# A change to a kernel

A Trainium2 kernel in raw Bass. Each change is traced through the code before it is run; then its result is given, and at the end why.

## The inputs

From the reference program:

~~~python
kernel_name = 'mk_flamingo_gated_d2_seqx_r4_fdd3f1'
~~~

The reference program's inputs, by name, type and shape:

~~~text
x: float32 [32, 128, 256]
ctx_1024: float32 [32, 128, 256]
mask_BxS2_ik0: int32 [32, 128]
g_xattn: float32 [2]
g_ffn: float32 [2]
L0_xattn_Wq: float32 [256, 256]
L0_xattn_bq: float32 [256]
L0_xattn_Wk: float32 [256, 256]
L0_xattn_bk: float32 [256]
L0_xattn_Wv: float32 [256, 256]
L0_xattn_bv: float32 [256]
L0_xattn_Wo: float32 [256, 256]
L0_xattn_bo: float32 [256]
L0_ffn_Wr: float32 [256, 8]
L0_ffn_br: float32 [8]
L0_ffn_W_up: float32 [4, 256, 682]
L0_ffn_b_up: float32 [4, 682]
L0_ffn_W_down: float32 [8, 682, 256]
L0_ffn_b_down: float32 [8, 256]
L1_xattn_w_sim: float32 [768]
L1_xattn_b_sim: float32 [1]
L1_xattn_W_qv: float32 [1024, 256]
L1_xattn_b_qv: float32 [256]
L1_ffn_wg: float32 [256, 8]
L1_ffn_W: float32 [8, 256, 256]
L1_ffn_b: float32 [8, 256]
~~~

## The kernel

This version passes the check below. Parts that the changes do not touch are left out, as marked.

~~~python
import numpy as np
import concourse.bass as bass
from concourse import mybir
from contextlib import ExitStack
F32 = mybir.dt.float32
BF16 = mybir.dt.bfloat16
I32 = mybir.dt.int32
ALU = mybir.AluOpType
ACT = mybir.ActivationFunctionType
AX = mybir.AxisListType
REDUCE_MAX = bass.bass_isa.ReduceOp.max
P = 128
BATCHES, SEQ, D = 32, 128, 256
# ... lines 14 to 17 left out
HALVES = D // P
# ... lines 19 to 39 left out
def setup(nc, S, T):
    with ExitStack() as ctx:
# ... lines 42 to 62 left out
        def _(pool):
            nc.gpsimd.memset(S["zero"][:], 0.0).then_inc(zeroed, 1)
            nc.gpsimd.memset(S["ident"][:], 0.0).then_inc(made, 1)
# ... lines 66 to 69 left out
            for m in (S["ident"], S["ident_b"]):
# ... lines 71 to 73 left out
        def _(dve):
            dve.wait_ge(loaded, 48)
            nc.vector.tensor_scalar(mask_add[:], mask_i[:], 0.0, MASKED, ALU.is_equal, ALU.mult).then_inc(masked, 1)
# ... lines 77 to 80 left out
def project_qkv(nc, S, T):
    with ExitStack() as ctx:
        sb = lambda n, s, d=F32: ctx.enter_context(nc.sbuf_tensor(n, s, d))
        sem = ctx.enter_context(Semaphores(nc)).new
        ident = S["ident"]
# ... lines 86 to 148 left out
        def _(pool):
            with pool.Fori(0, QUADS) as q:
                pool.wait_ge(moments_s, q + 1)
                nc.gpsimd.tensor_tensor(vareps[:], moments[:, :, 1], S["eps"][:], ALU.add).then_inc(vareps_s, 1)
# ... lines 153 to 155 left out
        def _(dve):
            def norm(q, par, n16, first):
# ... lines 158 to 168 left out
                for t in range(QUAD):
                    ins = nc.vector.tensor_scalar(xn[par][:, t, :], x_in[par][:, t, :], moments[:, t, 0:1], rstd[:, t:t + 1],
                                                  ALU.subtract, ALU.mult)
                ins.then_inc(xn_s, 1)
            def quad(q, par, first, fresh):
# ... lines 174 to 178 left out
                for h in range(HALVES):
                    dve.wait_ge(hi_s, 4 * q + (h + 1))
                    nc.vector.scalar_tensor_tensor(parts[par][:, 0, h, 1, :], ps_q[h][:], bias_qk[:, 0, h:h + 1],
                                                   parts[par][:, 0, h, 0, :], ALU.add, ALU.subtract).then_inc(lo_s, 1)
                for j in range(2):
# ... lines 184 to 186 left out
                    nc.vector.tensor_tensor(v_out[par][:, 2 * j:2 * j + 2, :], ps_v[j][:].rearrange("p (a d) -> p a d", a=2),
                                            bias_v[:], ALU.add).then_inc(v_s, 1)
                for h in range(HALVES):
                    dve.wait_ge(hi_s, 4 * q + (h + 3))
                    nc.vector.scalar_tensor_tensor(parts[par][:, 1, h, 1, :], ps_k[h][:], bias_qk[:, 1, h:h + 1],
                                                   parts[par][:, 1, h, 0, :], ALU.add, ALU.subtract).then_inc(lo_s, 1)
# ... lines 193 to 209 left out
        def _(act):
            def quad(q, par, first):
                for h in range(HALVES):
# ... lines 213 to 215 left out
                    nc.scalar.activation(xT[par][:, h, :], ps_x[h][:], ACT.Copy).then_inc(xt_s, 1)
# ... lines 217 to 233 left out
        def _(pe):
            def quad(q, par, n16, first):
# ... lines 236 to 238 left out
                for h in range(HALVES):
                    for t in range(QUAD):
                        ins = nc.tensor.transpose(ps_x[h][:, t * P:(t + 1) * P], xn[par][:, t, h * P:(h + 1) * P], ident[:])
# ... lines 242 to 245 left out
                for h in range(HALVES):
                    for t in range(QUAD):
                        ins = nc.tensor.transpose(ps_c[h][:, t * P:(t + 1) * P], c_in[par][:, t, h * P:(h + 1) * P], ident[:])
# ... lines 249 to 281 left out
    def plus(self, d):
        return Step(self.base, self.k + d)
    def count(self, per, extra):
        return self.base * (4 * per) + (self.k * per + extra)
    def dma(self, slots, per=1):
        return self.base * (4 // slots * 16 * per) + 16 * per * (self.k // slots + 1)
    def exists(self):
        return not isinstance(self.base, int) or 0 <= self.base * 4 + self.k < TILES
    def tile(self):
        return self.base * 4 + self.k
def wait(engine, semaphore, value):
    if not isinstance(value, int) or value > 0:
        engine.wait_ge(semaphore, value)
# ... lines 295 to 302 left out
def attention(nc, S, T):
    with ExitStack() as ctx:
        sb = lambda n, s, d=F32: ctx.enter_context(nc.sbuf_tensor(n, s, d))
        sem = ctx.enter_context(Semaphores(nc)).new
        ident, ident_b = S["ident"], S["ident_b"]
# ... lines 308 to 329 left out
        ps = [ctx.enter_context(nc.psum_tensor(f"pb{i}", [P, 512], F32)) for i in range(6)]
# ... lines 331 to 356 left out
        def _(sp):
# ... lines 358 to 362 left out
            def load_stacks(s):
                slot = s.k // 2 % 2
                wait(sp, st_ps, s.count(4, -8))
# ... lines 366 to 375 left out
            def load_tiles(s):
                slot = s.k % 2
                wait(sp, vw_s, s.count(1, -1))
                sp.dma_start(v_in[slot][:], v_t[:, bass.ds(s.tile(), 1), :].rearrange("p a d -> p (a d)")).then_inc(v_in_s[slot], 16)
                wait(sp, x1_s, s.count(1, -1))
# ... lines 381 to 401 left out
        def _(pool):
# ... lines 403 to 406 left out
            nc.gpsimd.tensor_scalar(bo[:], bo[:], S["tanh_g"][:, 0:1], None, ALU.mult).then_inc(thbo_s, 1)
# ... lines 408 to 412 left out
            def widen(s):
                slot = s.k % 2
                pool.wait_ge(v_in_s[slot], s.dma(2))
                wait(pool, ctx_ps, s.count(1, -1))
                nc.gpsimd.tensor_tensor(v_wide[slot][:, :, 0:HD], v_in[slot][:].rearrange("p (h d) -> p h d", h=HEADS),
                                        S["zero"][:, 0:D].rearrange("p (h d) -> p h d", h=HEADS), ALU.add).then_inc(vw_s, 1)
            def emit(s):
                if s.plus(1).exists():
                    widen(s.plus(1))
                if s.exists():
                    slot = s.k % 2
                    pool.wait_ge(x_in_s[slot], s.dma(2))
                    nc.gpsimd.tensor_tensor(x_res[slot][:], x_res[slot][:], bo[:], ALU.add).then_inc(xb_s, 1)
                if s.plus(-1).exists():
                    pool.wait_ge(mom_s, s.count(1, 0))
                    nc.gpsimd.tensor_tensor(vareps[:], moments[(s.k - 1) % 2][:, 1:2], S["eps"][:, 0:1], ALU.add).then_inc(ve_s, 1)
                    pool.wait_ge(ve_s, s.count(1, 0))
                    wait(pool, xn_s, s.count(1, -1))
# ... lines 431 to 434 left out
        def _(dve):
            def row_max(s, g):
                dve.wait_ge(s_ps, s.count(4, g + 1))
                wait(dve, nm_s, s.count(1, 0))
                nc.vector.tensor_reduce(neg_max[:, 4 * g:4 * g + 4], ps_s[g % 2][:].rearrange("p (h k) -> p h k", h=4),
                                        AX.X, ALU.max, negate=True).then_inc(max_s, 1)
            def split_max(s):
                dve.wait_ge(max_s, s.count(4, 4))
                wait(dve, nmT_ps, s.count(1, 0))
# ... lines 444 to 446 left out
            def max_out(s):
                dve.wait_ge(nmT_ps, s.count(1, 1))
                wait(dve, st_ps, s.count(4, 0))
                nc.vector.tensor_copy(nmT[:], ps_nmT).then_inc(nmT_s, 1)
            def normalise(s):
                heads = ps_ctxT[:].rearrange("p (h c) -> p h c", h=HEADS)
                dve.wait_ge(ctxT_ps, s.count(1, 1))
                nc.vector.reciprocal(inv_sum[:], heads[:, :, HD]).then_inc(inv_s, 1)
                dve.wait_ge(inv_s, s.count(1, 1))
                wait(dve, aT_ps, s.count(1, 0))
                nc.vector.tensor_tensor(attn[:].rearrange("p (h d) -> p h d", h=HEADS), heads[:, :, 0:HD],
                                        inv_sum[:].unsqueeze(2).broadcast_to([P, HEADS, HD]), ALU.mult).then_inc(attn_s, 1)
            def residual(s):
# ... lines 460 to 464 left out
                nc.vector.scalar_tensor_tensor(x1[slot][:], ps_o, S["tanh_g"][:, 0:1], x_res[slot][:],
                                               ALU.mult, ALU.add).then_inc(x1_s, 1)
# ... lines 467 to 470 left out
            def norm(s):
                slot = s.k % 2
                dve.wait_ge(rstd_s, s.count(1, 1))
                wait(dve, xnT_ps, s.count(1, -1))
                if s.plus(-2).exists():
                    dve.wait_ge(xn_out[slot], s.plus(-2).dma(2))
                nc.vector.tensor_scalar(xn[slot][:], x1[slot][:], moments[slot][:, 0:1], rstd[:],
                                        ALU.subtract, ALU.mult).then_inc(xn_s, 1)
# ... lines 479 to 501 left out
        def _(act):
            act.wait_ge(w_s, 64)
            def emit(s):
                if s.plus(-1).exists():
                    act.wait_ge(ctx_ps, s.count(1, 0))
                    wait(act, ctxT_ps, s.count(1, -1))
                    nc.scalar.activation(ctxT[:], ps_ctx[:], ACT.Copy).then_inc(ctxT_s, 1)
                if s.exists():
                    for g in range(4):
                        act.wait_ge(st_ps, s.count(4, g + 1))
                        if g < 2:
                            wait(act, ctx_ps, s.count(1, 0))
# ... lines 514 to 517 left out
                if s.plus(-2).exists():
                    act.wait_ge(xnT_ps, s.count(1, -1))
                    wait(act, lg_ps, s.count(1, -2))
                    nc.scalar.activation(xnT[:], ps_xnT.rearrange("p (h t) -> p h t", h=HALVES), ACT.Copy).then_inc(xnT_s, 1)
                if s.plus(-1).exists():
                    act.wait_ge(aT_ps, s.count(1, 0))
                    wait(act, o_ps, s.count(1, -1))
                    nc.scalar.activation(attnT[:], ps_aT.rearrange("p (h t) -> p h t", h=HALVES), ACT.Copy).then_inc(aT_s, 1)
# ... lines 526 to 531 left out
        def _(pe):
# ... lines 533 to 536 left out
            def scores(s, g):
# ... lines 538 to 540 left out
                wait(pe, max_s, s.count(4, g - 1))
# ... lines 542 to 545 left out
            def shifted(s, g):
                if g == 0:
                    pe.wait_ge(nmT_s, s.count(1, 1))
                wait(pe, exp_s, s.count(4, g - 1))
# ... lines 550 to 554 left out
            def context(s, g):
                pe.wait_ge(exp_s, s.count(4, g + 1))
                if g == 0:
                    pe.wait_ge(vw_s, s.count(1, 1))
                    wait(pe, ctxT_s, s.count(1, 0))
# ... lines 560 to 563 left out
            def emit(s):
# ... lines 565 to 580 left out
                if s.plus(-1).exists():
                    pe.wait_ge(ctxT_s, s.count(1, 0))
                    wait(pe, lg_s, s.count(1, -2))
                    for g in range(4):
                        ins = nc.tensor.transpose(ps_ctxT[:, g * P:(g + 1) * P], ctxT[:, g * P:(g + 1) * P], ident[:])
                    ins.then_inc(ctxT_ps, 1)
                if s.plus(-2).exists():
                    pe.wait_ge(xn_s, s.count(1, -1))
                    wait(pe, x1_s, s.count(1, -1))
                    for h in range(HALVES):
                        ins = nc.tensor.transpose(ps_xnT[:, h * P:(h + 1) * P], xn[s.k % 2][:, h * P:(h + 1) * P], ident[:])
# ... lines 592 to 594 left out
                if s.plus(-1).exists():
                    pe.wait_ge(attn_s, s.count(1, 0))
                    wait(pe, nmT_s, min_tile(s.count(1, 1)))
                    for h in range(HALVES):
                        ins = nc.tensor.transpose(ps_aT[:, h * P:(h + 1) * P], attn[:, h * P:(h + 1) * P], ident[:])
# ... lines 600 to 616 left out
            def max_T(s):
                pe.wait_ge(nm_s, s.count(1, 1))
                wait(pe, aT_s, s.count(1, -1))
# ... lines 620 to 631 left out
def route_top_k(nc, S, T):
    E, TT, N = EXPERTS, TOK_T, EXPERTS * TOK_T
    with ExitStack() as ctx:
# ... lines 635 to 647 left out
        count = sb("count", [P, 1], BF16)
# ... lines 649 to 665 left out
        ps = [ctx.enter_context(nc.psum_tensor(f"pc{i}", [P, 512], F32)) for i in range(6)]
        ps_l, ps_k, ps_n, ps_t, ps_c, ps_i = ps
        (lg_s, mx_s, sub_s, ex_s, sum_s, rec_s, sc_s, keyT_s, key_s, iota_s, tab_s, bit_s, thr0_s, cand_s, cnt_s, cntb_s, tot_s,
         step_s, thr_s, row_s, thrT_s, thrb_s, cmp_s, cnt1_s, red_s, scan_s, off_s, rank_s, early_s, mix_s, ch_s, cnt2_s, pos_s,
# ... lines 670 to 686 left out
        def _(pool):
# ... lines 688 to 701 left out
            for e in range(E):
# ... lines 703 to 705 left out
                nc.gpsimd.tensor_tensor(hot_v[e % 2][:, :, 1, :], hot_b[e % 2][:], tile_no[:], ALU.mult).then_inc(hott_s, 1)
        @block.scalar
        def _(act):
# ... lines 709 to 711 left out
            nc.scalar.activation(keys[:], ps_k[:, 0:2 * P], ACT.Copy).then_inc(key_s, 1)
        @block.vector
        def _(dve):
# ... lines 715 to 727 left out
            V.tensor_reduce(tmax[:], lg, AX.X, ALU.max).then_inc(mx_s, 1)
# ... lines 729 to 731 left out
            V.tensor_reduce(tsum[:], ex[:], AX.X, ALU.add).then_inc(sum_s, 1)
            dve.wait_ge(sum_s, 1)
            V.reciprocal(tsum[:], tsum[:]).then_inc(rec_s, 1)
            dve.wait_ge(rec_s, 1)
            V.tensor_tensor(score[:], ex[:], tsum[:].unsqueeze(2).broadcast_to([P, TT, E]), ALU.mult).then_inc(sc_s, 1)
            dve.wait_ge(key_s, 1)
            dve.wait_ge(bit_s, 8)
            with dve.Fori(0, KEY_BITS) as i:
# ... lines 740 to 742 left out
                V.tensor_scalar(junk[:], keys[:], cand[:].bitcast(F32), None, ALU.is_ge, ALU.add,
                                accum_out=count_f[:]).then_inc(cnt_s, 1)
# ... lines 745 to 747 left out
                V.tensor_scalar(step[:], ps_n[:, 0:1], CAP - 0.5, bit_f[:, bit], ALU.is_ge, ALU.mult).then_inc(step_s, 1)
# ... lines 749 to 751 left out
            V.tensor_copy(thr_row[:], thr[0:E, :].bitcast(F32).broadcast_to([E, P])).then_inc(row_s, 1)
# ... lines 753 to 758 left out
            def ranks(ps_c, done):
                tot = ps_c[:, N:]
                V.tensor_tensor_scan(scan[:].rearrange("p e t -> p (e t)"), S["keep"][:].rearrange("p e t -> p (e t)"), tot, 0.0,
                                     ALU.mult, ALU.add).then_inc(scan_s, 1)
# ... lines 763 to 765 left out
                V.tensor_tensor(rank[:], scan[:], ps_c[:, 0:N].rearrange("p (e t) -> p e t", e=E), ALU.add).then_inc(rank_s, 1)
# ... lines 767 to 769 left out
            V.tensor_reduce(n_above[:], ps_t[:, N:2 * N].rearrange("p (e t) -> p e t", e=E), AX.X, ALU.add).then_inc(red_s, 1)
            ranks(ps_c, 0)
            dve.wait_ge(red_s, 1)
            V.tensor_tensor(rank[:], rank[:], n_above[:].unsqueeze(2).broadcast_to([P, E, TT]), ALU.add).then_inc(early_s, 1)
            dve.wait_ge(early_s, 1)
            V.scalar_tensor_tensor(early[:].rearrange("p e t -> p (e t)"), rank[:].rearrange("p e t -> p (e t)"), CAP - 0.5,
                                   equal[:].rearrange("p e t -> p (e t)"), ALU.is_lt, ALU.mult).then_inc(mix_s, 1)
            dve.wait_ge(mix_s, 1)
            V.tensor_tensor(chosen[:], early[:], above[:], ALU.add).then_inc(ch_s, 1)
            dve.wait_ge(cnt2_s, 1)
            ranks(ps_i, 1)
            V.tensor_scalar(rank[:], rank[:], 2.0 * TOKENS, None, ALU.add).then_inc(pos_s, 1)
            dve.wait_ge(pos_s, 1)
            V.scalar_tensor_tensor(pos_i[:].rearrange("p e t -> p (e t)"), chosen[:].rearrange("p e t -> p (e t)"), -2.0 * TOKENS,
                                   rank[:].rearrange("p e t -> p (e t)"), ALU.mult, ALU.add).then_inc(posi_s, 1)
# ... lines 785 to 790 left out
            for e in range(E):
# ... lines 792 to 800 left out
                V.tensor_scalar(hot_v[par][:, :, 0, :], hot_b[par][:], part_no[:], None, ALU.mult).then_inc(hotv_s, 1)
# ... lines 802 to 804 left out
            V.scalar_tensor_tensor(idx_i[:], idx_f[:, :, 1, :], float(P), idx_f[:, :, 0, :], ALU.mult, ALU.add).then_inc(idxi_s, 1)
        @block.tensor
        def _(pe):
            for t in range(TT):
                ins = nc.tensor.transpose(ps_l[:, t * E:(t + 1) * E], S["logitsT"][:, t * P:(t + 1) * P], S["ident"][0:E, 0:E])
            ins.then_inc(lg_s, 1)
            pe.wait_ge(sc_s, 1)
            for j in range(2):
                ins = nc.tensor.transpose(ps_k[:, j * P:(j + 1) * P], score[:, j * SEG:(j + 1) * SEG, :].rearrange("p t e -> p (t e)"),
                                          S["ident"][:])
# ... lines 815 to 819 left out
            pe.wait_ge(row_s, 1)
            nc.tensor.transpose(ps_t[:, 0:E], thr_row[:], S["ident"][0:E, 0:E]).then_inc(thrT_s, 1)
# ... lines 822 to 837 left out
def expert_choice_ffn(nc, S, T):
# ... lines 839 to 842 left out
    with ExitStack() as ctx:
        sb = lambda n, s, d=F32: ctx.enter_context(nc.sbuf_tensor(n, s, d))
        sem = ctx.enter_context(Semaphores(nc)).new
        ident = S["ident"]
# ... lines 847 to 893 left out
        def _(pool):
# ... lines 895 to 902 left out
            def add(e, par):
# ... lines 904 to 906 left out
                for c in range(ST):
                    pool.indirect_dma_start(
                        out=T["resid"], out_offset=bass.IndirectOffsetOnAxis(ap=S["idx"][:, e, c:c + 1], axis=0),
                        in_=y[par][:, c, :], in_offset=None, compute_op=ALU.add).then_inc(added, 16)
            gather(0, 0, True)
            gather(1, 1, True)
            for e in range(EXPERTS):
                add(e, e % 2)
# ... lines 915 to 918 left out
        def _(dve):
            for i in range(2):
                nc.vector.memset(mid[i][MT - 1][:], 1.0).then_inc(one_s, 1)
            def emit(g, first, last):
                for par in range(2):
# ... lines 924 to 929 left out
                    nc.vector.tensor_scalar(gate[par][:], rows[par][:, :, bass.ds(g * 2 + (D + par), 1)].rearrange("p c a -> p (c a)"),
                                            S["tanh_g"][:, 2:3], None, ALU.mult).then_inc(gate_s, 1)
                    dve.wait_ge(gate_s, e + 1)
                    for c in range(ST):
# ... lines 934 to 937 left out
                        nc.vector.tensor_scalar(y[par][:, c, :], ps_y[c // 2][:, c % 2 * D:(c % 2 + 1) * D], gate[par][:, c:c + 1],
                                                None, ALU.mult).then_inc(y_s, 1)
            groups(dve, emit)
        @block.scalar
        def _(act):
            act.wait_ge(one_s, 2)
            def emit(g, first, last):
                for par in range(2):
# ... lines 946 to 949 left out
                    nc.scalar.activation(gT[par][:, 0, :], ps_t[0][:], ACT.Copy).then_inc(gT_s, 1)
# ... lines 951 to 960 left out
        def _(pe):
            def turn(e, par, n16, first):
# ... lines 963 to 965 left out
                for h in range(HALVES):
                    for c in range(ST):
                        ins = nc.tensor.transpose(ps_t[h][:, c * P:(c + 1) * P], rows[par][:, c, h * P:(h + 1) * P], ident[:])
# ... lines 969 to 990 left out
                                               w_dn[par][0:n, m, :], start=(m == 0), stop=(m == MT - 1))
                    if c % 2:
                        ins.then_inc(y_ps, 1)
            def emit(g, first, last):
                for par in range(2):
                    e = g * 2 + par
                    up(g, e, par, first)
                    if not (last and par == 1):
                        turn(e + 1, 1 - par, (g + (1 + par)) * 16 * ST, False)
                    down(g, e, par, first)
            turn(0, 0, 16 * ST, True)
            groups(pe, emit)
ROW1 = D + 4
DROPPED = 2 * TOKENS
def deep_steps(engine, emit, head, tail):
    for k in range(-head, 8):
        emit(Step(0, k))
    with engine.Fori(2, TILES // 4 - 1) as base:
        for k in range(4):
            emit(Step(base, k))
    for k in range(4 + tail):
        emit(Step(TILES // 4 - 1, k))
def bidirectional_attention(nc, S, T):
    E, HEAD, TAIL = EXPERTS, 3, 10
    with ExitStack() as ctx:
        sb = lambda n, s, d=F32: ctx.enter_context(nc.sbuf_tensor(n, s, d))
        four = lambda n, s, d=F32: [sb(f"{n}{i}", s, d) for i in range(4)]
        sem = ctx.enter_context(Semaphores(nc)).new
        ident = S["ident"]
        w_f = sb("w_f", [P, 4, HALVES, D])
        w_sim = sb("w_sim", [P, 3, HALVES])
        w1_row, b_sim = sb("w1_row", [P, D]), sb("b_sim", [P, 1])
        b_qv = sb("b_qv", [P, D])
        wg = sb("wg", [P, HALVES, EXPERTS])
        x_in, c_in, xb = four("dx_in", [P, D]), four("dc_in", [P, D]), four("dxb", [P, D])
        enc = four("enc", [P, D + 1])
        stats, moments = four("d_stats", [P, 6]), four("d_moments", [P, 2])
        vareps, rstd = four("d_vareps", [P, 1]), four("d_rstd", [P, 1])
        stats4, moments4 = four("d_stats4", [P, 6]), four("d_moments4", [P, 2])
        vareps4 = four("d_vareps4", [P, 1])
        encT, encW, hqT, ehqT = (four(n, [P, HALVES, P]) for n in ("encT", "encW", "hqT", "ehqT"))
        cT = four("d_cT", [P, HALVES, P])
        neg_max, row_sum, inv = four("d_neg_max", [P, 1]), four("d_row_sum", [P, 1]), four("d_inv", [P, 1])
        a_w, a_n, aT = four("a_w", [P, P]), four("a_n", [P, P]), four("d_aT", [P, P])
        prod = four("d_prod", [P, D])
        s1, v, v_max, v_sub, v_exp = (four("d_" + n, [P, 1]) for n in ("s1", "v", "vmax", "vsub", "vexp"))
        inv_b, hc_row, hc_col = four("d_inv_b", [1, 1]), four("d_hc_row", [1, D]), four("d_hc_col", [P, HALVES])
        w_c = four("d_w_c", [P, HALVES, D])
        row4 = four("d_row4", [P, D + 2])
        xn4, x4T = four("d_xn4", [P, D]), four("d_x4T", [P, HALVES, P])
        rows = sb("d_rows", [P, TILES, ROW1])
        lgT = sb("r_lgT", [EXPERTS, QUAD, P])
        prob, first = sb("r_prob", [P, QUAD, E]), sb("r_first", [P, QUAD, E])
        rev_i, rev = sb("r_rev_i", [P, QUAD, E], I32), sb("r_rev", [P, QUAD, E])
        base_i, base = sb("r_base_i", [P, QUAD, E], I32), sb("r_base", [P, QUAD, E])
        tok_i = sb("r_tok_i", [P, TILES], I32)
        tmax, tsum, inv_e, pmax, best = (sb("r_" + n, [P, QUAD]) for n in ("tmax", "tsum", "inv", "pmax", "best"))
        chosen = sb("r_chosen", [P, QUAD, E], BF16)
        seen = sb("r_seen", [P, E])
        rank, kept, place = sb("r_rank", [P, QUAD, E]), sb("r_kept", [P, QUAD, E]), sb("r_place", [P, QUAD, E])
        slot = sb("r_slot", [P, QUAD])
        dest = sb("r_dest", [P, QUAD, 1], I32)
        pool_spare, route_spare = sb("r_pool_spare", [P, 1]), sb("r_spare", [P, 1])
        ps = [ctx.enter_context(nc.psum_tensor(f"pe{i}", [P, 512], F32)) for i in range(8)]
        ps_t, ps_sim, ps_route, ps_hq, ps_out, ps_row, ps_col, ps_x4 = ps
        ps_a, ps_lg = ps_sim, ps_x4
        w_s, one_s, thb_s, tab_s = sem("pe_w"), sem("pe_one"), sem("pe_thb"), sem("pe_tab")
        x_in_s, c_in_s = [sem(f"pe_xin{i}") for i in range(4)], [sem(f"pe_cin{i}") for i in range(4)]
        (t_ps, enc_s, encT_s, cT_s, encW_s, sim_ps, max_s, exp_s, inv_s, an_s, a_ps, aT_s, hq_ps, hqT_s, ehqT_s, prod_s, s1_s, v_s,
         vmax_s, vsub_s, vexp_s, row_ps, invb_s, row_s, col_ps, col_s, wc_s, out_ps, x3_s, st_s, mom_s, ve_s, rstd_s, st4_s,
         mom4_s, ve4_s, rstd4_s, xn4_s, x4_ps, x4T_s, lg_ps, lg_s, xb_s, keep_s, stored_s) = (sem("pe_" + n) for n in (
            "t_ps", "enc", "encT", "cT", "encW", "sim_ps", "max", "exp", "inv", "an", "a_ps", "aT", "hq_ps", "hqT", "ehqT",
            "prod", "s1", "v", "vmax", "vsub", "vexp", "row_ps", "invb", "row", "col_ps", "col", "wc", "out_ps", "x3", "st", "mom", "ve",
            "rstd", "st4", "mom4", "ve4", "rstd4", "xn4", "x4_ps", "x4T", "lg_ps", "lg", "xb", "keep", "stored"))
        lt_ps, sub_s, pexp_s, chosen_s, cnt_ps, dest_s, sent_s, free_s, chain = (sem("pr_" + n) for n in (
            "lt_ps", "sub", "exp", "chosen", "cnt_ps", "dest", "sent", "free", "chain"))
        block = ctx.enter_context(nc.Block())
        x_t = T["resid"].rearrange("(t p) d -> p t d", p=P)
        c_t = T["ctx"].rearrange("(t p) d -> p t d", p=P)
        out_t = T["out"].rearrange("(t p) d -> p t d", p=P)
        one = lambda ap: ap.rearrange("p a d -> p (a d)")
        def quad_of(s, k):
            return s.plus(-k)
        def at(u, per, extra):
            return u.base * per + (u.k // 4 * per + extra)
        @block.sync
        def _(sp):
            def load(s):
                slot4 = s.k % 4
                wait(sp, enc_s, s.count(1, -3))
                wait(sp, xb_s, s.count(1, -3))
                sp.dma_start(x_in[slot4][:], one(x_t[:, bass.ds(s.tile(), 1), :])).then_inc(x_in_s[slot4], 16)
                wait(sp, hq_ps, s.count(1, -3))
# ... lines 1084 to 1104 left out
        def _(pool):
# ... lines 1106 to 1111 left out
            def power(u, mom, mom_sem, ve, ve_sem, out, out_sem):
                pool.wait_ge(mom_sem, u.count(1, 1))
                G.tensor_tensor(ve[u.k % 4][:], mom[u.k % 4][:, 1:2], S["eps"][:, 0:1], ALU.add).then_inc(ve_sem, 1)
# ... lines 1115 to 1118 left out
            def emit(s):
# ... lines 1120 to 1125 left out
                if u.exists():
                    pool.wait_ge(enc_s, u.count(1, 1))
                    wait(pool, s1_s, u.count(1, -3))
                    G.tensor_tensor(prod[u.k % 4][:], enc[u.k % 4][:, 0:D], w1_row[:], ALU.mult).then_inc(prod_s, 1)
                if s.exists():
                    pool.wait_ge(v_s, s.count(1, 1))
                    pool.wait_ge(x_in_s[slot4], s.dma(4))
                    wait(pool, x3_s, s.count(1, -3))
                    G.tensor_tensor(xb[slot4][:], x_in[slot4][:], b_qv[:], ALU.add).then_inc(xb_s, 1)
                    G.partition_all_reduce(v_max[slot4][:], v[slot4][:], P, REDUCE_MAX).then_inc(vmax_s, 1)
                u = s.plus(-3)
                if u.exists():
                    power(u, moments4, mom4_s, vareps4, ve4_s, rstd4_out, rstd4_s)
                u = s.plus(3)
                if u.exists():
                    power(u, moments, mom_s, vareps, ve_s, rstd_out, rstd_s)
                for k, sent in ((3, (0,)), (0, (1,)), (1, (2, 3))):
                    u = quad_of(s, 11 + (k + 1) % 4)
                    if s.k % 4 == k and u.exists():
                        pool.wait_ge(dest_s, at(u, 1, 1))
                        for j in sent:
                            pool.indirect_dma_start(out=T["slots"], out_offset=bass.IndirectOffsetOnAxis(ap=dest[:, j, :], axis=0),
                                                    in_=rows[:, u.tile() + j, :], in_offset=None,
                                                    bounds_check=TOKENS - 1, oob_is_err=False).then_inc(sent_s, 16)
            G.memset(pool_spare[:], 0.0).then_inc(free_s, 1)
            pool.wait_ge(w_s, 96)
            G.tensor_scalar(b_qv[:], b_qv[:], S["tanh_g"][:, 1:2], None, ALU.mult).then_inc(thb_s, 1)
            pool.wait_ge(thb_s, 1)
            for tile in range(-HEAD, TILES + TAIL):
                emit(Step(0, tile))
            pool.wait_ge(sent_s, 16 * TILES)
        @block.vector
        def _(dve):
            V = nc.vector
            def statistics(u):
                i = u.k % 4
                dve.wait_ge(x_in_s[i], u.dma(4))
                V.bn_stats(stats[i][:], x_in[i][:]).then_inc(st_s, 1)
                settle(nc, S, dve, st_s, u.count(1, 1))
                V.bn_aggr(moments[i][:], stats[i][:]).then_inc(mom_s, 1)
            def normalise(u):
                i = u.k % 4
                dve.wait_ge(mom_s, u.count(1, 1))
# ... lines 1169 to 1177 stand in the diff
                    V.tensor_scalar(encW[u.k % 4][:, h, :], encT[u.k % 4][:, h, :], w_sim[:, 2, h:h + 1], w_sim[:, 1, h:h + 1],
                                    ALU.mult, ALU.add).then_inc(encW_s, 1)
            def row_max(u):
                i = u.k % 4
                dve.wait_ge(sim_ps, u.count(1, 1))
                V.tensor_reduce(neg_max[i][:], ps_sim[:, 0:P], AX.X, ALU.max, negate=True).then_inc(max_s, 1)
                dve.wait_ge(s1_s, u.count(1, 1))
                dve.wait_ge(max_s, u.count(1, 1))
                V.tensor_scalar(v[i][:], s1[i][:], b_sim[:], neg_max[i][:], ALU.add, ALU.subtract).then_inc(v_s, 1)
            def sub_max(u):
# ... lines 1188 to 1199 stand in the diff
                V.tensor_copy(hc_col[i][:], ps_col[:, 0:HALVES]).then_inc(col_s, 1)
                dve.wait_ge(col_s, u.count(1, 1))
                for h in range(HALVES):
                    V.scalar_tensor_tensor(w_c[i][:, h, :], w_f[:, 3, h, :], hc_col[i][:, h:h + 1], w_f[:, 0, h, :],
                                           ALU.mult, ALU.add).then_inc(wc_s, 1)
            def scale_a(u):
                i = u.k % 4
                dve.wait_ge(exp_s, u.count(1, 1))
                V.reciprocal(inv[i][:], row_sum[i][:]).then_inc(inv_s, 1)
                dve.wait_ge(inv_s, u.count(1, 1))
                V.tensor_scalar(a_n[i][:], a_w[i][:], inv[i][:], None, ALU.mult).then_inc(an_s, 1)
            def product(u):
                i = u.k % 4
                dve.wait_ge(hqT_s, u.count(1, 1))
                V.tensor_tensor(ehqT[i][:], hqT[i][:], encT[i][:], ALU.mult).then_inc(ehqT_s, 1)
            def residual(u):
                i = u.k % 4
                dve.wait_ge(out_ps, u.count(1, 1))
                dve.wait_ge(xb_s, u.count(1, 1))
                wait(dve, keep_s, u.count(1, -3))
                V.scalar_tensor_tensor(row4[i][:, 0:D], ps_out[:, 0:D], S["tanh_g"][:, 1:2], xb[i][:], ALU.mult, ALU.add).then_inc(x3_s, 1)
                dve.wait_ge(x3_s, u.count(1, 1))
                V.bn_stats(stats4[i][:], row4[i][:, 0:D]).then_inc(st4_s, 1)
            def aggregate(u):
                i = u.k % 4
                settle(nc, S, dve, st4_s, u.count(1, 1))
                V.bn_aggr(moments4[i][:], stats4[i][:]).then_inc(mom4_s, 1)
            def normalise4(u):
                i = u.k % 4
                dve.wait_ge(mom4_s, u.count(1, 1))
                dve.wait_ge(rstd4_s, u.count(1, 1))
                V.tensor_copy(row4[i][:, D:D + 1], moments4[i][:, 0:1])
                V.tensor_scalar(xn4[i][:], row4[i][:, 0:D], moments4[i][:, 0:1], row4[i][:, D + 1:D + 2],
                                ALU.subtract, ALU.mult).then_inc(xn4_s, 1)
            LINKS = 13
            over_e = lambda m: m[:].unsqueeze(2).broadcast_to([P, QUAD, E])
            flat = lambda m: m[:].rearrange("p t e -> p (t e)")
            route = lambda i: ps_route[:, i * QUAD * E:(i + 1) * QUAD * E].rearrange("p (t e) -> p t e", e=E)
            def link(u, i, ins):
                ins.then_inc(chain, 1)
                dve.wait_ge(chain, at(u, LINKS, i))
            def route_shift(u):
                dve.wait_ge(lt_ps, at(u, 1, 1))
                link(u, 1, V.tensor_reduce(tmax[:], route(0), AX.X, ALU.max))
                V.tensor_tensor(prob[:], route(0), over_e(tmax), ALU.subtract).then_inc(sub_s, 1)
            def route_choose(u):
                dve.wait_ge(pexp_s, at(u, 1, 1))
                link(u, 2, V.tensor_reduce(tsum[:], prob[:], AX.X, ALU.add))
                link(u, 3, V.reciprocal(inv_e[:], tsum[:]))
                link(u, 4, V.tensor_tensor(prob[:], prob[:], over_e(inv_e), ALU.mult))
                link(u, 5, V.tensor_reduce(pmax[:], prob[:], AX.X, ALU.max))
                link(u, 6, V.tensor_tensor(first[:], prob[:], over_e(pmax), ALU.is_equal))
                link(u, 7, V.tensor_tensor(first[:], first[:], rev[:], ALU.mult))
                link(u, 8, V.tensor_reduce(best[:], first[:], AX.X, ALU.max))
                V.tensor_tensor(chosen[:], first[:], over_e(best), ALU.is_equal).then_inc(chosen_s, 1)
            def route_place(u):
                dve.wait_ge(cnt_ps, at(u, 1, 1))
                link(u, 9, V.tensor_tensor(rank[:], route(1), seen[:].unsqueeze(1).broadcast_to([P, QUAD, E]), ALU.add))
                V.tensor_tensor(seen[:], seen[:], ps_route[:, 2 * QUAD * E:2 * QUAD * E + E], ALU.add)
                V.tensor_tensor(place[:], rank[:], base[:], ALU.add)
                link(u, 10, V.scalar_tensor_tensor(flat(kept), flat(rank), CAP - 0.5, flat(chosen), ALU.is_lt, ALU.mult))
                link(u, 11, V.tensor_tensor(place[:], place[:], kept[:], ALU.mult))
                V.tensor_scalar(rows[:, bass.ds(u.tile(), QUAD), D + 2], pmax[:], S["tanh_g"][:, 3:4], None, ALU.mult)
                link(u, 12, V.tensor_reduce(slot[:], place[:], AX.X, ALU.add))
                dve.wait_ge(free_s, at(u, 1, 1))
                link(u, 13, V.tensor_scalar(dest[:, :, 0], slot[:], float(DROPPED), None, ALU.add))
                dve.wait_ge(keep_s, u.count(1, 4))
                V.memset(route_spare[:], 0.0).then_inc(dest_s, 1)
# ... lines 1268 to 1274 stand in the diff
                if now:
# ... lines 1276 to 1283 stand in the diff
                    route_shift(quad_of(s, 8))
                if s.k % 4 == 1 and quad_of(s, 9).exists():
                    route_choose(quad_of(s, 9))
                if s.k % 4 == 2 and quad_of(s, 10).exists():
                    route_place(quad_of(s, 10))
                if s.plus(-3).exists():
                    aggregate(s.plus(-3))
                if s.plus(1).exists():
# ... lines 1292 to 1297 stand in the diff
                    statistics(s.plus(3))
                if s.plus(2).exists():
                    normalise(s.plus(2))
            dve.wait_ge(one_s, 4)
            dve.wait_ge(tab_s, 3)
            V.tensor_copy(rev[:], rev_i[:])
            V.tensor_copy(base[:], base_i[:])
            V.memset(seen[:], 0.0)
            V.tensor_copy(rows[:, :, D + 3], tok_i[:]).then_inc(tab_s, 1)
            dve.wait_ge(tab_s, 4)
            dve.wait_ge(w_s, 96)
            deep_steps(dve, emit, HEAD, TAIL)
        @block.scalar
        def _(act):
            def copy(dst, src, s_):
                nc.scalar.activation(dst, src, ACT.Copy).then_inc(s_, 1)
            def emit(s):
                halves = lambda p: p.rearrange("p (h t) -> p h t", h=HALVES)
                i = s.k % 4
# ... lines 1317 to 1322 stand in the diff
                    act.wait_ge(xn4_s, u4.count(1, 1))
                    copy(one(rows[:, bass.ds(u4.tile(), 1), 0:D + 2]), row4[j][:], keep_s)
                if s.plus(-1).exists():
                    v_i = (s.k - 1) % 4
                    act.wait_ge(vsub_s, s.count(1, 0))
                    nc.scalar.activation(v_exp[v_i][:], v_sub[v_i][:], ACT.Exp).then_inc(vexp_s, 1)
                if s.exists():
                    act.wait_ge(a_ps, s.count(1, 1))
                    copy(aT[i][:], ps_a[:, P:2 * P], aT_s)
                u = s.plus(1)
                if u.exists():
                    act.wait_ge(t_ps, u.count(1, 1))
                    copy(encT[u.k % 4][:], halves(ps_t[:, 0:D]), encT_s)
                    copy(cT[u.k % 4][:], halves(ps_t[:, D:2 * D]), cT_s)
                if u4.exists():
                    act.wait_ge(x4_ps, u4.count(1, 1))
                    copy(x4T[j][:], halves(ps_x4[:, 0:D]), x4T_s)
# ... lines 1340 to 1345 stand in the diff
                    copy(lgT[:, j, :], ps_lg[0:EXPERTS, D:D + P], lg_s)
                u = quad_of(s, 8)
                if s.k % 4 == 0 and u.exists():
                    act.wait_ge(sub_s, at(u, 1, 1))
                    nc.scalar.activation(prob[:], prob[:], ACT.Exp).then_inc(pexp_s, 1)
            deep_steps(act, emit, HEAD, TAIL)
        @block.tensor
        def _(pe):
            M = nc.tensor
            def emit(s):
                i = s.k % 4
                if s.exists():
                    pe.wait_ge(encW_s, s.count(2, 2))
                    pe.wait_ge(cT_s, s.count(1, 1))
                    wait(pe, aT_s, s.count(1, 0))
                    for h in range(HALVES):
                        ins = M.matmul(ps_sim[:, 0:P], encW[i][:, h, :], cT[i][:, h, :], start=(h == 0), stop=(h == HALVES - 1))
                    ins.then_inc(sim_ps, 1)
                u = s.plus(-3)
                if u.exists():
                    pe.wait_ge(ehqT_s, u.count(1, 1))
                    pe.wait_ge(wc_s, u.count(2, 2))
                    wait(pe, x3_s, u.count(1, 0))
                    n, j = 0, u.k % 4
                    for op, w in ((hqT[j], w_f[:, 1]), (ehqT[j], w_f[:, 2]), (encT[j], w_c[j][:])):
                        for h in range(HALVES):
                            ins = M.matmul(ps_out[:, 0:D], op[:, h, :], w[:, h, :], start=(n == 0), stop=(n == 5))
                            n += 1
                    ins.then_inc(out_ps, 1)
                if s.exists():
                    pe.wait_ge(an_s, s.count(1, 1))
                    M.transpose(ps_a[:, P:2 * P], a_n[i][:], ident[:]).then_inc(a_ps, 1)
                u = s.plus(1)
                if u.exists():
                    j = u.k % 4
                    pe.wait_ge(enc_s, u.count(1, 1))
                    pe.wait_ge(c_in_s[j], u.dma(4))
                    wait(pe, cT_s, u.count(1, 0))
                    for h in range(HALVES):
                        M.transpose(ps_t[:, h * P:(h + 1) * P], enc[j][:, h * P:(h + 1) * P], ident[:])
                    for h in range(HALVES):
                        ins = M.transpose(ps_t[:, D + h * P:D + (h + 1) * P], c_in[j][:, h * P:(h + 1) * P], ident[:])
                    ins.then_inc(t_ps, 1)
                u = s.plus(-4)
                if u.exists():
                    pe.wait_ge(xn4_s, u.count(1, 1))
                    wait(pe, lg_s, u.count(1, 0))
                    for h in range(HALVES):
                        ins = M.transpose(ps_x4[:, h * P:(h + 1) * P], xn4[u.k % 4][:, h * P:(h + 1) * P], ident[:])
                    ins.then_inc(x4_ps, 1)
                u = s.plus(-1)
# ... lines 1397 to 1409 stand in the diff
                    wait(pe, hqT_s, s.count(1, 0))
                    for h in range(HALVES):
                        ins = M.matmul(ps_hq[:, h * P:(h + 1) * P], c_in[i][:, h * P:(h + 1) * P], aT[i][:], start=True, stop=True)
                    ins.then_inc(hq_ps, 1)
                u = s.plus(-4)
                if u.exists():
                    pe.wait_ge(x4T_s, u.count(1, 1))
                    for h in range(HALVES):
                        ins = M.matmul(ps_lg[0:EXPERTS, D:D + P], wg[:, h, :], x4T[u.k % 4][:, h, :], start=(h == 0), stop=(h == HALVES - 1))
                    ins.then_inc(lg_ps, 1)
                u = quad_of(s, 7)
                if s.k % 4 == 3 and u.exists():
                    pe.wait_ge(lg_s, u.count(1, 4))
                    wait(pe, chain, at(u, 13, -3))
                    M.matmul(ps_route[:, 0:E], lgT[:, 0, :], ident[0:E, 0:E], start=True, stop=True)
                    for t in range(1, QUAD):
                        ins = M.transpose(ps_route[:, t * E:(t + 1) * E], lgT[:, t, :], ident[0:E, 0:E])
                    ins.then_inc(lt_ps, 1)
                u = quad_of(s, 10)
                if s.k % 4 == 2 and u.exists():
                    pe.wait_ge(chosen_s, at(u, 1, 1))
                    C = QUAD * E
                    for t in range(QUAD):
                        M.matmul(ps_route[:, C + t * E:C + (t + 1) * E], S["before"][:], chosen[:, t, :], start=True, stop=(t == 0))
                        for r in range(t):
                            M.matmul(ps_route[:, C + t * E:C + (t + 1) * E], S["ones_b"][:], chosen[:, r, :], start=False, stop=(r == t - 1))
                    for t in range(QUAD):
                        ins = M.matmul(ps_route[:, 2 * C:2 * C + E], S["ones_b"][:], chosen[:, t, :], start=(t == 0), stop=(t == QUAD - 1))
                    ins.then_inc(cnt_ps, 1)
            pe.wait_ge(w_s, 96)
            deep_steps(pe, emit, HEAD, TAIL)
def first_choice_ffn(nc, S, T):
    ST = CAP // P
    with ExitStack() as ctx:
        sb = lambda n, s, d=F32: ctx.enter_context(nc.sbuf_tensor(n, s, d))
        two = lambda n, s, d=F32: [sb(f"{n}{i}", s, d) for i in range(2)]
        sem = ctx.enter_context(Semaphores(nc)).new
        rows, xn, rT = [sb(f"g_rows{i}", [P, ST, ROW1]) for i in range(4)], two("g_xn", [P, ST, D]), two("g_rT", [P, HALVES, CAP])
        w, bias = two("g_w", [P, HALVES, D]), two("g_b", [P, D])
        yb, y, idx = two("g_yb", [P, ST, D]), two("g_y", [P, ST, D]), two("g_idx", [P, ST], I32)
        ps = [ctx.enter_context(nc.psum_tensor(f"pg{i}", [P, 512], F32)) for i in range(8)]
        w_in, sent = ([sem(f"pg_{n}{i}") for i in range(2)] for n in ("w", "sent"))
# ... lines 1452 to 1480 left out
        def _(act):
            def emit(e, par, n16, first, last):
                for h in range(HALVES):
# ... lines 1484 to 1486 left out
                    nc.scalar.activation(rT[par][:, h, :], ps[par * 2 + h][:], ACT.Copy).then_inc(rT_s, 1)
# ... lines 1488 to 1490 left out
        def _(dve):
            def norm(e, par, n16, first):
# ... lines 1493 to 1495 left out
                for c in range(ST):
                    nc.vector.tensor_scalar(xn[par][:, c, :], rows[e % 4][:, c, 0:D], rows[e % 4][:, c, D:D + 1], rows[e % 4][:, c, D + 1:D + 2],
                                            ALU.subtract, ALU.mult).then_inc(xn_s, 1)
            def emit(e, par, n16, first, last):
# ... lines 1500 to 1504 left out
                nc.vector.tensor_scalar(idx[par][:], rows[e % 4][:, :, D + 3], -1.0, float(TOKENS), ALU.mult, ALU.add).then_inc(idx_s, 1)
                dve.wait_ge(w_in[par], n16 * 2)
                for j in range(2):
                    dve.wait_ge(y_ps, e * 2 + (j + 1))
                    nc.vector.tensor_tensor(yb[par][:, 2 * j:2 * j + 2, :], ps[4 + par * 2 + j][:].rearrange("p (c d) -> p c d", c=2),
                                            bias[par][:].unsqueeze(1).broadcast_to([P, 2, D]), ALU.add).then_inc(yb_s, 1)
                    dve.wait_ge(yb_s, e * 2 + (j + 1))
                    for c in (2 * j, 2 * j + 1):
                        nc.vector.scalar_tensor_tensor(y[par][:, c, :], yb[par][:, c, :], rows[e % 4][:, c, D + 2:D + 3],
                                                       rows[e % 4][:, c, 0:D], ALU.mult, ALU.add).then_inc(y_s, 1)
# ... lines 1515 to 1518 left out
        def _(pe):
            def turn(e, par, first):
# ... lines 1521 to 1523 left out
                for h in range(HALVES):
                    for c in range(ST):
                        ins = nc.tensor.transpose(ps[par * 2 + h][:, c * P:(c + 1) * P], xn[par][:, c, h * P:(h + 1) * P], S["ident"][:])
# ... lines 1527 to 1543 left out
def program(nc, T):
    with ExitStack() as ctx:
        def keep(name, shape, dtype=F32):
            return ctx.enter_context(nc.sbuf_tensor("s_" + name, shape, dtype))
        S = {name: keep(name, shape, dtype) for name, shape, dtype in (
            ("ident", [P, P], F32), ("ident_b", [P, P], BF16), ("minus_half", [P, QUAD], F32), ("eps", [P, QUAD], F32), ("spare", [P, 1], F32), ("tanh_g", [P, 4], F32),
# ... lines 1550 to 1592 left out
~~~

## The check

Each version is built for the chip and then run in the instruction-level simulator with its race detector on. The run must end, and the outputs must be finite and agree with the reference within bounds. A version can fail by a data race, a semaphore race, a deadlock, NaN or inf, wrong values, a read of memory that it has not written, or a refusal by the build. The simulator fills memory that was never written with NaN and refuses most reads of bytes that still belong to an earlier tile.

## Change 1, to the kernel above

~~~diff
--- before.py
+++ after.py
@@ -1169,9 +1169,6 @@
                 dve.wait_ge(rstd_s, u.count(1, 1))
                 V.tensor_scalar(enc[i][:, 0:D], x_in[i][:], moments[i][:, 0:1], rstd[i][:],
                                 ALU.subtract, ALU.mult).then_inc(enc_s, 1)
-            def dot_w1(u):
-                dve.wait_ge(prod_s, u.count(1, 1))
-                V.tensor_reduce(s1[u.k % 4][:], prod[u.k % 4][:], AX.X, ALU.add).then_inc(s1_s, 1)
             def weigh(u):
                 dve.wait_ge(encT_s, u.count(1, 1))
                 for h in range(HALVES):
@@ -1188,12 +1185,10 @@
                 i = u.k % 4
                 dve.wait_ge(vmax_s, u.count(1, 1))
                 V.tensor_tensor(v_sub[i][:], v[i][:], v_max[i][:], ALU.subtract).then_inc(vsub_s, 1)
-            def context_row(u):
+            def context_sum(u):
                 i = u.k % 4
                 dve.wait_ge(row_ps, u.count(1, 1))
                 V.reciprocal(inv_b[i][:], ps_row[0:1, D:D + 1]).then_inc(invb_s, 1)
-                dve.wait_ge(invb_s, u.count(1, 1))
-                V.tensor_scalar(hc_row[i][:], ps_row[0:1, 0:D], inv_b[i][:], None, ALU.mult).then_inc(row_s, 1)
             def fold(u):
                 i = u.k % 4
                 dve.wait_ge(col_ps, u.count(1, 1))
@@ -1268,7 +1263,6 @@
             def emit(s):
                 now = s.exists()
                 if now:
-                    dot_w1(s)
                     row_max(s)
                 if s.plus(-4).exists():
                     normalise4(s.plus(-4))
@@ -1276,8 +1270,6 @@
                     scale_a(s)
                 if s.plus(-1).exists():
                     sub_max(s.plus(-1))
-                if s.plus(-2).exists():
-                    context_row(s.plus(-2))
                 if s.plus(-3).exists():
                     residual(s.plus(-3))
                 if s.k % 4 == 0 and quad_of(s, 8).exists():
@@ -1292,6 +1284,8 @@
                     weigh(s.plus(1))
                 if s.plus(-2).exists():
                     fold(s.plus(-2))
+                if s.plus(-1).exists():
+                    context_sum(s.plus(-1))
                 if now:
                     product(s)
                 if s.plus(3).exists():
@@ -1317,6 +1311,8 @@
                 u4 = s.plus(-4)
                 j = u4.k % 4
                 if s.exists():
+                    act.wait_ge(prod_s, s.count(1, 1))
+                    nc.scalar.activation(prod[i][:], prod[i][:], ACT.Copy, accum_out=s1[i][:]).then_inc(s1_s, 1)
                     act.wait_ge(max_s, s.count(1, 1))
                     nc.scalar.activation(a_w[i][:], ps_sim[:, 0:P], ACT.Exp, bias=neg_max[i][:], accum_out=row_sum[i][:]).then_inc(exp_s, 1)
                 if u4.exists():
@@ -1340,6 +1336,10 @@
                 if s.exists():
                     act.wait_ge(hq_ps, s.count(1, 1))
                     copy(hqT[i][:], halves(ps_hq[:, 0:D]), hqT_s)
+                u = s.plus(-1)
+                if u.exists():
+                    act.wait_ge(row_ps, u.count(1, 1))
+                    copy(hc_row[u.k % 4][:], ps_row[0:1, 0:D], row_s)
                 if u4.exists():
                     act.wait_ge(lg_ps, u4.count(1, 1))
                     wait(act, lt_ps, at(u4.plus(-j), 1, 0))
@@ -1397,13 +1397,15 @@
                 if u.exists():
                     pe.wait_ge(vexp_s, u.count(1, 1))
                     wait(pe, row_s, u.count(1, 0))
+                    wait(pe, invb_s, u.count(1, 0))
                     M.matmul(ps_row[0:1, 0:D + 1], v_exp[u.k % 4][:], enc[u.k % 4][:], start=True, stop=True).then_inc(row_ps, 1)
                 u = s.plus(-2)
                 if u.exists():
                     pe.wait_ge(row_s, u.count(1, 1))
+                    pe.wait_ge(invb_s, u.count(1, 1))
                     wait(pe, col_s, u.count(1, 0))
                     for h in range(HALVES):
-                        ins = M.matmul(ps_col[:, h:h + 1], hc_row[u.k % 4][:, h * P:(h + 1) * P], ident[0:1, 0:1], start=True, stop=True)
+                        ins = M.matmul(ps_col[:, h:h + 1], hc_row[u.k % 4][:, h * P:(h + 1) * P], inv_b[u.k % 4][:], start=True, stop=True)
                     ins.then_inc(col_ps, 1)
                 if s.exists():
                     pe.wait_ge(aT_s, s.count(1, 1))
~~~

### Trace

**Step 1. The hunks in order.**
- H1: `dot_w1` leaves the DVE, with its wait on `prod_s`, its read of `prod`, its write of `s1` and its increment of `s1_s`.
- H2: `context_row` becomes `context_sum`. It keeps the reciprocal of `ps_row[0:1, D:D + 1]` into `inv_b` (`invb_s`). It loses the wait on `invb_s`, the write of `hc_row` and the increment of `row_s`.
- H3, H4: the calls `dot_w1(s)` and `context_row(s.plus(-2))` are removed.
- H5: `context_sum(s.plus(-1))` is called after `fold` and before `product`.
- H6: ACT waits on `prod_s`, copies `prod[i]` in place with `accum_out=s1[i]` and increments `s1_s`.
- H7: ACT waits on `row_ps`, copies `ps_row[0:1, 0:D]` into `hc_row` and increments `row_s`.
- H8: the PE waits on `invb_s` before the `ps_row` and `ps_col` matmuls. The moving operand of the latter becomes `inv_b`.

**Step 2. Counts.** `u.count(1, 1)` is tile + 1 and `u.count(1, 0)` is tile. `s1_s` still rises once per tile, now on ACT at step s for tile s. `row_s` rises once per tile on ACT at step tile + 1, and `invb_s` once per tile on the DVE at step tile + 1. Every tile 0 to TILES−1 is reached, since `deep_steps` runs TAIL = 10 steps past the end. No wait constant disagrees with these totals.

**Step 3. `prod` and `s1`.** Pool writes `prod[u.k % 4]` and increments `prod_s`; ACT waits `prod_s >= s + 1` before reading it. Can Pool overwrite `prod[0]` for tile 4 while ACT rewrites it for tile 0? Pool has `wait(pool, s1_s, u.count(1, -3))`, which is 1 for tile 4, and that increment is attached to the ACT instruction itself. `row_max` waits `s1_s >= s + 1` before reading `s1[i]`. Can ACT overwrite `s1[0]` at step 4 before `row_max(0)` read it? ACT step 3 waited `max_s >= 4`, from `row_max(3)`, and ACT step 1 waited `vsub_s >= 1`, which follows `vmax_s`, which follows Pool's wait on `v_s >= 1`. That chain closes it. A Copy with an accumulator output, fp32 in SBUF, sums along the free dimension, the same quantity `tensor_reduce` formed. The next ACT instruction, the Exp, touches `ps_sim`, `neg_max`, `a_w` and `row_sum`, none of them written by the new copy.

**Step 4. A cycle through `prod_s`?** ACT step s now blocks on `prod_s >= s + 1` ahead of `max_s`. The line that sets `u` for Pool's `prod` is left out. The printed order has Pool's `prod` ahead of its wait on `v_s`, and `v_s` for tile s needed `s1_s`, so `prod` of tile s is issued before that wait. DVE `row_max(s)` increments `max_s` and then waits on `s1_s`; ACT needs only `prod_s` for that increment. The printed lines give no cycle.

**Step 5. A cycle through `row_s` and `invb_s`?** PE step s, row matmul for tile s−1, waits `row_s >= s−1` and `invb_s >= s−1`. Both come from step s−1 on ACT and DVE (tile s−2), which need `row_ps >= s−1` from PE step s−1. The column matmul for tile s−2 needs the same values. DVE step s runs `fold(s−2)` (needs `col_ps` of PE step s), then `context_sum(s−1)` (needs `row_ps >= s`, earlier in PE step s), then `product(s)`. ACT step s copies `hqT` and then waits `row_ps >= s`, already raised before `hq_ps`. For s = 1: PE waits 0 and 0, skipped by `wait`; `row_ps` becomes 1; both readers proceed. For s = 2: PE waits 1 and 1, met in step 1. All dependences point backwards, so nothing hangs.

**Step 6. PE against the readers of `ps_row`.** The next write of `ps_row` waits for both `row_s` and `invb_s` of the previous tile, so it follows both reads. Both reads wait on `row_ps`. The PE write is ordered on each side.

**Step 7. `hc_row`, `inv_b` and the values.** ACT rewrites `hc_row[0]` for tile 4 after `row_ps >= 5` (PE step 5); the PE read it at step 2, and the Trainium skill, "PSUM — Partial Sum Buffer", states that matmuls start and complete in program order. `inv_b[0]` is covered by the same wait on the DVE. The PE reads each only after `row_s` and `invb_s` reach tile + 1. The matmul takes `hc_row` as [1, 128] and `inv_b` as [1, 1], both fp32 in SBUF at partition 0, the same shape as the replaced identity slice. Its result is `hc_row.T * inv_b`, the earlier normalised column up to rounding.

**Step 8. The two readers of `ps_row` against each other.** Before the change both reads of bank `ps_row` (`pe5`) were on the DVE. Now ACT reads columns 0 to 255 and the DVE reads column 256, both on partition 0, so the same bank and quadrant. Both are released by `row_ps >= s`. Does anything order them?
- ACT step s: wait `hq_ps >= s + 1`, copy `hqT` (`hqT_s`), wait `row_ps`, copy from `ps_row` (`row_s`).
- DVE step s: `fold(s−2)`, wait `row_ps`, reciprocal from `ps_row` (`invb_s`), then `product(s)` waits `hqT_s >= s + 1`.

ACT before DVE: the DVE has no wait on `row_s`, and `fold(s−2)` rests on `col_ps`, which carries only `row_s >= s−1`, the previous tile. DVE before ACT: ACT has no wait on `invb_s`. Its wait on `hq_ps >= s + 1` carries what the PE waited for in step s, namely `invb_s >= s−1`, again the previous tile. The wait on `hqT_s` in `product` comes after the reciprocal and points from ACT to the DVE, so it does not hold the ACT copy back. For s = 1, tile 0: ACT's copy and the DVE's reciprocal share only `row_ps >= 1`. For a middle step s = 10 the PE has seen `invb_s >= 9`, while the reciprocal in question raises it to 10. The last tile is no different.

The Trainium skill, "PSUM — Partial Sum Buffer", states that two engines on one bank and quadrant at once raise a collision, ScalarE read against VectorE read included, even at disjoint columns. The two reads are unordered for every tile, which is a PSUM bank conflict.

**Step 9. Remaining places.** No buffer or semaphore is added, so space is unchanged. `hc_row`, `inv_b` and `s1` are each written before the first read, behind the waits of steps 3 and 7. The ACT instruction after the new copy reads `ps_lg`, another bank, under its own waits.

**Step 10. Forecast.** Counts, cycles, slot reuse and values close. The one open finding is step 8: no semaphore chain orders the ACT read and the DVE read of bank `ps_row` for the same tile, from tile 0 onward. The timing may often put the reciprocal first, but no line enforces it. The version is expected to fail as a data race, a PSUM bank conflict on `ps_row` between the `hc_row` copy and the reciprocal in `context_sum`.

Verdict before the run: it fails with a data race (chance of passing: 27 in 100).

### Result

The version failed with a data race.

~~~text
PsumBankConflict: PSUM bank conflict (core 0): Activation READ(pe5) and the earlier DVE READ(pe5) both use PSUM bank 5, partitions 0-31, and nothing orders them: the earlier instruction is DVE instruction #913 and engine Activation is only synchronized with DVE instructions through #910.
Prior Instruction I-5906 : DVE Reciprocal wait:S[pe_row_ps]>=1 out=[dt.float32@d_inv_b0_set:[[1, 1], [1, 1]]] in=[dt.float32@pe5_set+256:[[512, 1], [1, 1]]]  update:S[pe_invb]++1
Current Instruction I-6804 : ACT Activation wait:S[pe_row_ps]>=1 out=[dt.float32@d_hc_row0_set:[[256, 1], [1, 256]]] in=[dt.float32@pe5_set:[[512, 1], [1, 256]], 0, 1, 0] func=ActivationFunctionType.Copy  update:S[pe_row]++1
~~~

## Trying a fix

Step 8 found this. Both instructions wait only for `pe_row_ps>=1`: prior I-5906 is the tile 0 reciprocal, current I-6804 the `hc_row` copy. Activation knows DVE through #910, not #913. A same-tile `invb_s` wait on ACT, after the `hqT` copy that `product` needs, supplies the order.

~~~diff
--- before.py
+++ after.py
@@ -1340,4 +1340,5 @@
                 if u.exists():
                     act.wait_ge(row_ps, u.count(1, 1))
+                    act.wait_ge(invb_s, u.count(1, 1))
                     copy(hc_row[u.k % 4][:], ps_row[0:1, 0:D], row_s)
                 if u4.exists():
~~~

`invb_s` reaches tile + 1 when the reciprocal completes, so the ACT read of `pe5` follows it for every tile. The new risk is a cycle. At step s the DVE needs `encT_s` from ACT and `col_ps` from the PE before `context_sum(s-1)`, and at some steps `cnt_ps`; none needs the row copy of step s. The count matches one increment per tile. A fault hidden behind this early conflict remains the main doubt. Chance of passing: 88 in 100.

The patched version passed the check.

The run confirms that one same-tile wait orders the two reads and that no hidden fault shows in the simulator; the patched version was not run on a chip. It cures the fault. The two reads may not overlap in any case; what the patch adds is that ACT's row copy and the work behind it wait for the reciprocal, which follows `fold`. A wait on `row_s` in `context_sum` is another possible place, untested. The PE's two `invb_s` waits are now implied by `row_s`.

## Why change 1 failed

The deciding rule is in the Trainium skill, "PSUM — Partial Sum Buffer": two engines must not use one bank and 32-partition quadrant at once, reads against reads and disjoint columns included. Before the change both reads stood on the DVE in `context_row`, so one engine read the bank.

A chip is harmed whenever the two reads overlap in time: by that page the run ends with status 1004 and colliding reads mostly return wrong data (not run).

The trace in hindsight. Step 8 decided it by looking for a chain between the two readers in both directions. Step 4 rested on the left-out line that sets `u` for Pool's `prod`, and said so. Step 10 left the order in time open; the message gives it only for tile 0 in this run: the reciprocal came first and the check still objected. The patched version keeps the ACT copy with `accum_out=s1[i]` and `inv_b` as the matmul operand, so steps 3 and 4 and the values of step 7 hold in the simulator; on a chip they are not run.

To carry over. When a change moves one access of a PSUM tensor to another engine, list every other engine that reads or writes that bank and quadrant, and look for a semaphore chain between each pair of accesses, for the same tile and for neighbouring ones. A shared wait on the producing matmul does not order them, even at disjoint columns.
